# A change to a kernel

A Trainium2 kernel in raw Bass. Each change is traced through the code before it is run; then its result is given, and at the end why.

## The inputs

From the reference program:

~~~python
kernel_name = 'mk_gnn_ffn_d2_gnn_r8_2bf898'
~~~

The reference program's inputs, by name, type and shape:

~~~text
x: float32 [6250, 256]
src: int32 [106250]
dst: int32 [106250]
edge_attr_3: float32 [106250, 3]
L0_gnn_W: float32 [256, 256]
L0_gnn_a_src: float32 [8, 32]
L0_gnn_a_dst: float32 [8, 32]
L0_gnn_edge_W: float32 [256, 3]
L0_gnn_edge_b: float32 [256]
L0_gnn_bias: float32 [256]
L0_ffn_W_fx: float32 [256, 512]
L0_ffn_b_fx: float32 [512]
L0_ffn_W_x: float32 [256, 512]
L0_ffn_b_x: float32 [512]
L0_ffn_W_slice: float32 [64, 64]
L0_ffn_b_slice: float32 [64]
L0_ffn_W_q: float32 [64, 64]
L0_ffn_W_k: float32 [64, 64]
L0_ffn_W_v: float32 [64, 64]
L0_ffn_W_out: float32 [512, 256]
L0_ffn_b_out: float32 [256]
L0_ffn_temperature: float32 [1, 8, 1, 1]
L1_gnn_W_u: float32 [8, 256]
L1_gnn_b_u: float32 [8]
L1_gnn_W_v: float32 [8, 256]
L1_ffn_Wr: float32 [256, 8]
L1_ffn_br: float32 [8]
L1_ffn_ln_g: float32 [8, 256]
L1_ffn_ln_b: float32 [8, 256]
L1_ffn_W1: float32 [8, 256, 1024]
L1_ffn_b1: float32 [8, 1024]
L1_ffn_W2: float32 [8, 1024, 256]
L1_ffn_b2: float32 [8, 256]
~~~

## The kernel

This version passes the check below. Parts that the changes do not touch are left out, as marked.

~~~python
import numpy as np
import concourse.bass as bass
from concourse import mybir
from contextlib import ExitStack
F32 = mybir.dt.float32
BF16 = mybir.dt.bfloat16
I32 = mybir.dt.int32
ALU = mybir.AluOpType
ACT = mybir.ActivationFunctionType
AX = mybir.AxisListType.X
N = 6250
E = 106250
# ... lines 13 to 16 left out
NT = N // P
EP = E // P
Q = 128
QT = -(-N // Q)
NPAD = QT * Q
QL = N - (QT - 1) * Q
C = 4
# ... lines 24 to 27 left out
RW = D + 2 * H
# ... lines 29 to 34 left out
X = 8
HID = 1024
MT = 106
# ... lines 38 to 43 left out
    def link(self, ins, wait=True):
# ... lines 45 to 48 left out
    def wait(self, n=None):
# ... lines 50 to 56 left out
def over(ap, axis, n):
    a = ap.unsqueeze(axis)
    shape = list(a.shape)
    shape[axis] = n
    return a.broadcast_to(shape)
def peeled(eng, n, body):
    body(0, True)
    with eng.Fori(1, n) as u:
# ... lines 65 to 80 left out
class Norm:
# ... lines 82 to 87 left out
    def statistics(self, eng, v, x):
        n = self.unroll
        with eng.Fori(0, self.nt // n) as u:
# ... lines 91 to 104 left out
def sort_nodes(nc, K, ins, dr):
    with ExitStack() as stack:
        m = Mem(nc, stack)
        J, R, RB, W, GT, PG, B = 2, 10, 5, 10, 10, 5, 2
# ... lines 109 to 177 left out
        x_in = m.sem("p_x_in"); e_in = m.sem("p_e_in"); w_in = m.sem("p_w_in"); d_in = m.sem("p_d_in")
# ... lines 179 to 188 left out
        rows0 = dr["rows0"][0:N, :].rearrange("(p t) c -> p t c", t=NT)
        cols = [(a, min(a + 8, NT)) for a in range(0, NT, 8)]
        lanes = (slice(0, PF), slice(PF, P))
        with nc.Block() as block:
            @block.sync
            def _(sp):
                sp.dma_start(dst0[:], ins["dst"].rearrange("(p j e) -> p j e", p=P, j=J)[:, :, 0], allow_slow_non_contiguous=True).then_inc(d_in, 16)
# ... lines 196 to 201 left out
                for l in lanes:
                    sp.dma_start(dr["rec"][0:E, :].rearrange("(p e) c -> p (e c)", p=P)[l, :].bitcast(F32), rec[l, :, :].rearrange("p e c -> p (e c)")).then_inc(rec_out, 16)
                sp.wait_ge(consts, 2)
                sp.dma_start(dr["rec"][E:E + WIN * C, :].rearrange("(o e) c -> o (e c)", o=1).bitcast(F32), zrow[0:1, 0:4 * WIN * C]).then_inc(rec_out, 16)
                sp.dma_start(dr["rows0"][N:NPAD, :], zrow[:]).then_inc(misc_out, 16)
                sp.dma_start(dr["rows1"][N:NPAD, :], zrow[:]).then_inc(misc_out, 16)
                with sp.Fori(0, NT // W) as u:
                    for r in range(W):
                        sp.wait_ge(row_ok, W * u + (r + 1))
                        for l in lanes:
                            sp.dma_start(rows0[l, bass.ds(W * u + r, 1), :].rearrange("p a c -> p (a c)"), row[l, r % RB, :]).then_inc(row_out[r % RB], 16)
# ... lines 213 to 217 left out
            def _(pool):
# ... lines 219 to 225 left out
                pool.iota(padc[:], pattern=[[0, 1]], base=N - QL, channel_multiplier=1, allow_small_or_imprecise_dtypes=True)
# ... lines 227 to 238 left out
                pool.affine_select(out=padc[:], in_=padc[:], compare_op=ALU.is_ge, fill=0.0, base=-QL, pattern=[[0, 1]],
# ... lines 240 to 249 left out
                for t in range(NT):
# ... lines 251 to 254 left out
                    pool.indirect_dma_start(out=drow[:, t % R, :], out_offset=None, in_=dview,
                                            in_offset=bass.IndirectOffsetOnAxis(ap=blk_i[:, t:t + 1], axis=0)
# ... lines 257 to 260 left out
            def _(dve):
# ... lines 262 to 271 left out
                dve.wait_ge(d_in, 16)
# ... lines 273 to 324 left out
                ch.link(v.reduce_sum(posf[:], rank[:], axis=AX))
# ... lines 326 to 341 left out
                v.tensor_copy(K["pt"][:, 0:QT - 1, 0], whole[:, 0, 0:QT - 1])
                v.tensor_scalar(K["pt"][:, QT - 1, 0:1], whole[:, 0, QT - 1:QT], padc[:], None, ALU.add)
                v.tensor_copy(K["rp"][:], whole[:, 1, :])
                dve.wait_ge(dT_ok, 1)
                ch.link(v.reduce_max(dmax[:], pD[0:QT, :], axis=AX))
# ... lines 347 to 455 left out
                                         start=(g == 0 and i == 0), stop=(g == NT // PG - 1 and i == PG - 1))
                    last.then_inc(placed, 1)
                pe.wait_ge(wx_ok, 1)
                turn(0, 0)
                group(0, True, False)
                group(1, False, False)
                group(2, False, False)
                ranks()
                group(3, False, False)
                group(4, False, True)
                for g in range(NT // PG):
                    place(g)
                pe.wait_ge(deg_ok, 1)
                t_.transpose(pD[0:QT, :], K["deg"][:], K["ident"][:]).then_inc(dT_ok, 1)
                pe.wait_ge(cnt_ok, 1)
                t_.matmul(pC[:, 0, 0:QT + 1], cf[:], K["tri"][0:QT, 0:QT + 1], start=True, stop=True)
                t_.matmul(pC[:, 1, 0:QT + 1], wf[:], K["tri"][0:QT, 0:QT + 1], start=True, stop=True)
                t_.matmul(pC[:, 1, QT + 1:QT + 2], none[:], K["ones"][0:QT, 0:1], start=True, stop=True)
                t_.matmul(pC[:, 2, 0:QT], c8[:], K["ident"][0:QT, 0:QT], start=True, stop=True)
                t_.matmul(pD[:, 0:QT], K["ones"][0:QT, :], diag[:], start=True, stop=True).then_inc(pre_ok, 1)
def groups(eng, K):
    return eng.value_load(K["ct"][0:1, QT + 1:QT + 2], min_val=1, max_val=CMAX // 4 - 4)
def windows(nc, K, dr, m, dall):
    T = lambda n: m.sem("x_" + n)
    GT = 7
    GS = QT // GT
    win = m.sb("x_win", [Q, QT, WIN * C, 4], I32)
    idx0 = m.sb("x_idx0", [Q, QT], I32)
    mk = m.sb("x_mk", [Q, GT, WIN * C])
    tailw = m.sb("x_tailw", [Q, WIN * C, 4], I32)
    more = m.sb("x_more", [Q, WIN * C, 4], I32)
    midx = m.sb("x_midx", [Q, 1], I32)
    shift = m.sb("x_shift", [Q, 1])
    kcur = m.sb("x_kcur", [Q, 1])
    left = m.sb("x_left", [Q, 1])
    mmk = m.sb("x_mmk", [Q, WIN * C])
    mdest = m.sb("x_mdest", [1, 1], I32)
    d_in = T("d_in"); idx_ok = T("idx_ok"); win_in = [T(f"win_in{g}") for g in range(GS)]; masked = T("masked")
    put = {"sp": T("put_sp"), "act": T("put_act")}; all_put = T("all_put")
    zeroed = T("zeroed"); tail_ok = T("tail_ok"); tail_out = T("tail_out"); mch = T("mch"); pace = T("pace")
    kset = T("kset"); xch = T("xch"); midx_ok = T("midx_ok"); more_in = T("more_in"); more_ok = T("more_ok"); more_out = T("more_out"); stored = T("stored")
    count = lambda eng: eng.value_load(K["wt"][0:1, QT:QT + 1], min_val=1, max_val=WMAX)
    flat = lambda ap: ap.rearrange("p e c -> p (e c)")
    to_slots = lambda at: dr["slots"][:, bass.ds(at, WIN), :].rearrange("q a c -> q (a c)")
    chunks = win[:].rearrange("q t (w e) c -> q (t w) (e c)", e=C)
    S3 = 3
    def store(eng, who, mine):
        def part(to, of):
            eng.dma_start(dr["slots"][:, bass.ds(to, S3), :], chunks[:, bass.ds(of, S3), :]).then_inc(put[who], 16)
        at = lambda t: eng.value_load(K["ct"][0:1, bass.ds(t, 1)], min_val=0, max_val=CMAX - WIN)
        def heads(g):
            for r in mine:
                t = GT * g + r
                part(at(t), WIN * t)
                part(eng.value_load(K["dc"][0:1, bass.ds(t, 1)], min_val=0, max_val=CMAX + S3 * (QT - 1)), WIN * t + S3)
        def ends(g):
            for r in mine:
                t = GT * g + r
                by = eng.value_load(K["sb"][0:1, bass.ds(t, 1)], min_val=0, max_val=WIN - S3)
                part(at(t) + by, by + WIN * t)
        n = len(mine)
        eng.wait_ge(masked, 1)
        heads(0)
        with eng.Fori(1, GS) as g:
            eng.wait_ge(masked, g + 1)
            eng.sem_inc(pace, 1)
            eng.wait_ge(put[who], 16 * n * (3 * g - 1))
            eng.sem_inc(pace, 1)
            ends(g - 1)
            heads(g)
        eng.wait_ge(put[who], 16 * n * (3 * GS - 1))
        ends(GS - 1)
        eng.wait_ge(put[who], 16 * n * 3 * GS)
    with nc.Block() as block:
        @block.gpsimd
        def _(pool):
            pool.memset(tailw[:], 0).then_inc(zeroed, 1)
            pool.wait_ge(zeroed, 1)
            pool.memset(tailw[:, :, 0], N).then_inc(tail_ok, 1)
            pool.wait_ge(idx_ok, 1)
# ... lines 536 to 550 stand in the diff
            v.tensor_scalar(idx0[:], K["rp"][:], float(E - 1), None, ALU.min).then_inc(idx_ok, 1)
            ch = Chain(dve, mch)
            for g in range(GS):
                ts = slice(g * GT, (g + 1) * GT)
                if g:
                    dve.wait_ge(masked, g)
                ch.link(v.tensor_tensor(mk[:], over(K["iota64"][:, 0:WIN * C], 1, GT), over(K["deg"][:, ts], 2, WIN * C), ALU.is_ge))
                dve.wait_ge(win_in[g], 16 * GT)
                src = win[:, ts, :, 0]
                v.scalar_tensor_tensor(src, mk[:], float(N), src, ALU.mult, ALU.max).then_inc(masked, 1)
            dve.sem_inc(stored, 1)
            t0 = dve.value_load(K["wt"][0:1, QT + 1:QT + 2], min_val=0, max_val=QT - 1)
            with dve.Fori(0, QT - t0) as u:
                t = nc.s_assert_within(u + t0, 0, QT - 1)
                lo = dve.value_load(K["wt"][0:1, bass.ds(t, 1)], min_val=0, max_val=WMAX - 1)
                hi = dve.value_load(K["wt"][0:1, bass.ds(t + 1, 1)], min_val=1, max_val=WMAX)
                tc = bass.ds(t, 1)
                v.memset(kcur[:], float(WIN * C)).then_inc(kset, 1)
                with dve.Fori(lo, hi) as f:
                    dve.wait_ge(kset, u + 1)
                    dve.sem_inc(pace, 1)
                    dve.wait_ge(stored, f + 1)
                    dve.sem_inc(pace, 1)
                    xc = Chain(dve, xch, 6 * f)
                    xc.link(v.tensor_tensor(shift[:], kcur[:], K["cap"][:, tc], ALU.min))
                    v.tensor_scalar(midx[:], K["rp"][:, tc], shift[:], float(E - 1), ALU.add, ALU.min).then_inc(midx_ok, 1)
                    xc.link(v.tensor_tensor(left[:], K["deg"][:, tc], shift[:], ALU.subtract))
                    xc.link(v.tensor_scalar(mmk[:], K["iota64"][:, 0:WIN * C], left[:], float(N), ALU.is_ge, ALU.mult))
                    xc.link(v.scalar_tensor_tensor(mdest[:], shift[0:1, :], 1.0 / C, K["ct"][0:1, tc], ALU.mult, ALU.add))
                    xc.link(v.tensor_scalar(kcur[:], kcur[:], float(WIN * C), None, ALU.add))
                    dve.wait_ge(more_in, 16 * f + 16)
                    dve.sem_inc(pace, 1)
                    xc.link(v.tensor_tensor(more[:, :, 0], more[:, :, 0], mmk[:], ALU.max))
                    dve.sem_inc(more_ok, 1)
        @block.scalar
        def _(act):
            store(act, "act", range(GT // 2))
            act.sem_inc(all_put, 1)
        @block.sync
        def _(sp):
            at = lambda ap: sp.value_load(ap, min_val=0, max_val=CMAX - WIN)
            to = at(K["end"][:])
            sp.wait_ge(tail_ok, 1)
            sp.dma_start(to_slots(to), flat(tailw[:])).then_inc(tail_out, 16)
            store(sp, "sp", range(GT // 2, GT))
            sp.wait_ge(tail_out, 16)
            sp.wait_ge(all_put, 1)
            with sp.Fori(0, count(sp)) as f:
                sp.wait_ge(more_ok, f + 1)
                sp.sem_inc(pace, 1)
                to = at(mdest[:])
                sp.dma_start(to_slots(to), flat(more[:])).then_inc(more_out, 16)
                sp.wait_ge(more_out, 16 * f + 16)
                sp.sem_inc(stored, 1)
def graph(nc, K, ins, dr, layer):
    first_layer = layer == 0
    rows_d, xk = dr[f"rows{layer}"], K["x"]
    L = f"g{layer}_"
    MW = D + H
    with ExitStack() as stack:
        m = Mem(nc, stack)
        if first_layer:
            dall = m.sb(L + "dall", [Q, QT, RW])
            with ExitStack() as s2:
                windows(nc, K, dr, Mem(nc, s2), dall)
        R = 4
        recs = m.sb(L + "recs", [Q, R, REC])
        rows = m.sb(L + "rows", [Q, R, C, RW])
        msg = m.sb(L + "msg", [Q, 2, C, MW])
        al = m.sb(L + "al", [Q, 2, (C + 1) * H])
        dd = m.sb(L + "dd", [Q, 2, (C + 1) * H])
        cs = m.sb(L + "cs", [Q, 2, H])
        accs = m.sb(L + "accs", [Q, 2, MW])
        den = m.sb(L + "den", [Q, H])
        accf = m.sb(L + "accf", [Q, MW])
        pA = m.ps(L + "pA", [Q, 2, 512])
        pp = m.ps(L + "pp", [Q, 512])
        if first_layer:
            LW = HD + 2
            ew = m.sb(L + "ew", [128, C, D])
            prod = m.sb(L + "prod", [Q, 2, C * H, LW])
            recT = m.sb(L + "recT", [128, 2, Q])
            pE = m.ps(L + "pE", [Q, 2, C * D])
            pRT = m.ps(L + "pRT", [REC, 512])
        else:
            sdst = K["sdst"]
            fin = m.sb(L + "fin", [Q, D])
        S = lambda n: m.sem(L + n)
        rec_in = [S(f"rec_in{r}") for r in range(R)]; rows_in = [S(f"rows_in{r}") for r in range(R)]
        rows_ok = S("rows_ok"); w_in = S("w_in"); w_zero = S("w_zero"); pace = S("pace"); cch = S("cch"); fch = S("fch")
# ... lines 641 to 646 stand in the diff
            return (eng.value_load(K["ct"][0:1, bass.ds(t, 1)], min_val=0, max_val=CMAX - 2 * WIN),
                    eng.value_load(K["lt"][0:1, bass.ds(t, 1)], min_val=2, max_val=CMAX - WIN))
        def by_tile(eng, body, end):
            def tile(t, lo, last):
                body(t, lo, True, False, False)
                with eng.Fori(lo + 1, last) as i:
                    body(t, i, False, False, False)
                body(t, last, False, True, isinstance(t, int) and t == QT - 1)
                return last
            tile(0, 0, bounds(eng, 0)[1])
            with eng.Fori(1, QT - 1) as t:
                tile(t, *bounds(eng, t))
            end(tile(QT - 1, *bounds(eng, QT - 1)))
        with nc.Block() as block:
            @block.sync
            def _(sp):
                n2 = groups(sp, K)
                if first_layer:
                    sp.wait_ge(w_zero, 2)
                    for j in range(C):
                        sp.dma_start(ew[4 * j + 1:4 * j + 4, j, :], ins["L0_gnn_edge_WT"]).then_inc(w_in, 16)
                        sp.dma_start(ew[REC:REC + 1, j, :], ins["L0_gnn_edge_b"].unsqueeze(0)).then_inc(w_in, 16)
# ... lines 669 to 685 stand in the diff
                        sp.sem_inc(pace, 1)
                else:
                    for r in range(R):
                        relay(n2 + 1, r)
# ... lines 690 to 707 stand in the diff
                                                    ).then_inc(rows_in[r], 16)
# ... lines 709 to 718 stand in the diff
                t_ = nc.tensor
                n2 = groups(pe, K)
                def transpose(u, r):
                    first = isinstance(u, int) and u == 0 and r == 0
                    u, r = u + r // R, r % R
                    pe.wait_ge(rec_in[r], 16 * u + 16)
                    if not first:
                        pe.sem_inc(pace, 1)
                        pe.wait_ge(recT_ok, 4 * u + r)
                    t_.transpose(pRT[:, 0:Q], recs[:, r, :], K["ident"][:]).then_inc(recT_ps, 1)
                def encode(i, b, early):
                    pe.wait_ge(recT_ok, i + 1)
                    if not early:
                        pe.sem_inc(pace, 1)
                        pe.wait_ge(enc_free, i - 1)
                    for c in range(0, C * D, 512):
                        last = t_.matmul(pE[:, b, c:c + 512], recT[:, b, :], ew[:].rearrange("p c d -> p (c d)")[:, c:c + 512], start=True, stop=True)
                    last.then_inc(enc_ok, 1)
                def aggregate(i, b, first):
                    pe.wait_ge(msg_ok, i + 1)
                    pe.sem_inc(pace, 1)
                    if not first:
                        pe.wait_ge(acc_ok, i)
                        pe.sem_inc(pace, 1)
                    for j in range(C):
                        t_.matmul(pA[:, b, 0:MW], K["ident"][:], msg[:, b, j, :], start=(j == 0), stop=False)
                    pe.wait_ge(acc_ok, i + 1)
                    t_.matmul(pA[:, b, 0:MW], K["ident"][:], accs[:, b, :], start=False, stop=True).then_inc(agg_ok, 1)
                def group(u, first):
                    for r in range(R):
                        i = 4 * u + r
                        if first_layer:
                            encode(i + 2, r % 2, False)
                            transpose(u, r + 3)
                        if not (first and r == 0):
                            aggregate(i - 1, (r - 1) % 2, first and r == 1)
                pe.wait_ge(w_zero, 3)
                t_.matmul(pA[:, 1, 0:MW], K["ident"][:], accs[:, 0, :], start=True, stop=True).then_inc(agg_ok, 1)
                if first_layer:
                    pe.wait_ge(w_in, 32 * C)
                    transpose(0, 0)
                    transpose(0, 1)
                    encode(0, 0, True)
                    transpose(0, 2)
                    encode(1, 1, True)
                peeled(pe, n2 + 2, group)
                aggregate(4 * n2 + 7, 1, False)
            @block.scalar
            def _(act):
                s = nc.scalar
                def record(i, b, early):
                    act.wait_ge(recT_ps, i + 1)
                    act.sem_inc(pace, 1)
                    if not early:
                        act.wait_ge(enc_ok, i - 1)
                        act.sem_inc(pace, 1)
                    s.activation(row_of(recT[0:REC, b, :]) if not isinstance(b, int) else recT[0:REC, b, :], pRT[:, 0:Q], ACT.Copy).then_inc(recT_ok, 1)
                def lanes(t, i, early):
                    act.wait_ge(rows_ok, i + 1)
                    act.sem_inc(pace, 1)
                    if not early:
                        act.wait_ge(dd_ok, i - 1)
                        act.sem_inc(pace, 1)
                    to = prod[:, bass.ds(i % 2, 1), :, :].rearrange("p a (c h) w -> p (a c) h w", h=H)
                    s.activation(to[:, :, :, HD], rows[:, bass.ds(i % R, 1), :, D:D + H].rearrange("p a c w -> p (a c) w"), ACT.Copy)
                    s.activation(to[:, :, :, HD + 1], over(row_of(dall[:, bass.ds(t, 1), D + H:RW]), 1, C), ACT.Copy).then_inc(lane_ok, 1)
                def body(t, i, opens, closes, ends):
                    start = isinstance(i, int) and i == 0
                    b2 = bass.ds(i % 2, 1)
                    act.wait_ge(dd_ok, i + 1)
                    act.sem_inc(pace, 1)
                    if not start:
                        act.wait_ge(agg_ok, i)
                        act.sem_inc(pace, 1)
                    d_ = row_of(dd[:, b2, :])
                    s.activation(by_chunk_head(msg[:, b2, :, :])[:, :, :, HD], d_[:, 0:C * H].rearrange("p (c h) -> p c h", h=H), ACT.Exp)
                    s.activation(pp[:, 0:C * H], d_[:, 0:C * H], ACT.Exp).then_inc(pp_ok, 1)
                    if not opens:
                        s.activation(row_of(cs[:, b2, :]), d_[:, C * H:], ACT.Exp).then_inc(cs_ok, 1)
                    if first_layer and not ends:
                        lanes(t + 1 if closes else t, i + 1, start)
                    if first_layer:
# ... lines 801 to 814 left out
                if first_layer:
# ... lines 816 to 822 left out
            def _(dve):
# ... lines 824 to 826 left out
                if first_layer:
                    v.memset(recT[:], 1.0)
                    v.memset(ew[:], 0.0).then_inc(w_zero, 1)
                v.memset(accs[:], 0.0).then_inc(w_zero, 1 if first_layer else 2)
                dve.wait_ge(w_zero, 3)
                heads = lambda ap: ap.rearrange("p (c h) -> p c h", h=H)
                def products(t, i):
# ... lines 834 to 837 left out
                    v.scalar_tensor_tensor(to, row_of(pE[:, b2, :]).rearrange("p (c h w) -> p c h w", c=C, h=H), 0.0,
                                           over(by_head(row_of(dall[:, bass.ds(t, 1), 0:D])), 1, C), ALU.max, ALU.mult).then_inc(enc_free, 1)
                def messages(i):
# ... lines 841 to 843 left out
                    if first_layer:
# ... lines 845 to 849 left out
                def finish(t, got):
                    fc = Chain(dve, fch, (2 if first_layer else 3) * t)
                    fc.link(v.tensor_scalar(den[:], by_head(got)[:, :, HD], 1e-10, None, ALU.max))
                    fc.link(v.reciprocal(den[:], den[:]))
                    if first_layer:
                        to = row_of(dall[:, bass.ds(t, 1), 0:D])
# ... lines 856 to 860 left out
                def body(t, i, opens, closes, ends):
                    start = isinstance(i, int) and i == 0
# ... lines 863 to 867 left out
                    if first_layer:
# ... lines 869 to 872 left out
                        ch.link(v.reduce_sum(sc, prod[:, b2, :, :].rearrange("p a g w -> p (a g) w"), axis=AX), wait=False)
# ... lines 874 to 883 left out
                    ch.link(v.reduce_max(mnb, alb[:, 0:n * H].rearrange("p (c h) -> p h c", h=H), axis=AX))
                    v.tensor_tensor(heads(row_of(dd[:, b2, :])[:, 0:n * H]), heads(alb[:, 0:n * H]), over(mnb, 1, n), ALU.subtract).then_inc(dd_ok, 1)
                    assert ch.n == NL, ch.n
                    if first_layer and not ends:
                        products(t + 1 if closes else t, i + 1)
                    if closes and not (isinstance(t, int) and t == 0):
# ... lines 890 to 897 left out
                if first_layer:
                    products(0, 0)
                by_tile(dve, body, end)
        if first_layer:
            with nc.Block() as block:
                @block.vector
                def _(dve):
                    dve.wait_ge(x_in, 16 * QT)
                    nc.vector.tensor_tensor(xk[:], xk[:], dall[:, :, 0:D], ALU.add).then_inc(x_ok, 1)
                    dve.wait_ge(x_ok, 1)
def paired(eng, n, body):
    body(0, True, False)
    with eng.Fori(1, n - 1) as u:
        body(u, False, False)
    body(n - 1, False, True)
def slice_ffn(nc, K, ins, dr):
    with ExitStack() as stack:
# ... lines 915 to 929 left out
        with ExitStack() as s2:
            m2 = Mem(nc, s2)
            T = lambda n: m2.sem("f0_" + n)
# ... lines 933 to 993 left out
        with ExitStack() as s2:
            m2 = Mem(nc, s2)
            T = lambda n: m2.sem("f1_" + n)
# ... lines 997 to 1012 left out
            with nc.Block() as block:
# ... lines 1014 to 1019 left out
                def _(sp):
                    sp.wait_ge(zeroed, 2)
                    sp.dma_start(dr["xs"].rearrange("(t p) c -> p t c", p=Q), over(zero[:], 1, MT)).then_inc(z_out, 16)
                    sp.wait_ge(z_out, 16)
                @block.tensor
                def _(pe):
                    t_ = nc.tensor
                    def turn(u, r):
                        pe.wait_ge(xn_ok, W * u + (r + 1))
                        if not (isinstance(u, int) and u == 0 and r == 0):
# ... lines 1030 to 1042 left out
                    def group(u, first, last_group):
                        for r in range(W + 1 if last_group else W):
# ... lines 1045 to 1050 left out
                            q = QL if ends else Q
# ... lines 1052 to 1105 left out
                def _(dve):
                    v = nc.vector
                    v.memset(xn[:, :, D:D + 1], 1.0).then_inc(one, 1)
                    def front(u, r, early):
# ... lines 1110 to 1117 left out
                        ch.link(v.reduce_max(top[:, b, :], g3(lg[:, b, :]), axis=AX))
                        v.tensor_tensor(g3(lg[:, b, :]), g3(lg[:, b, :]), over(top[:, b, :], 2, G), ALU.subtract).then_inc(sub_ok, 1)
                    def back(u, r, early):
# ... lines 1121 to 1124 left out
                        ch.link(v.reduce_sum(den[:, b, :], g3(lg[:, b, :]), axis=AX))
# ... lines 1126 to 1140 left out
        with ExitStack() as s2:
            m2 = Mem(nc, s2)
            T = lambda n: m2.sem("f2_" + n)
# ... lines 1144 to 1163 left out
            with nc.Block() as block:
# ... lines 1165 to 1208 left out
                def _(dve):
# ... lines 1210 to 1227 left out
                    ch.link(v.reduce_max(red[:], g3(pq[:]), axis=AX))
                    v.tensor_tensor(g3(at[:]), g3(pq[:]), over(red[:], 2, G), ALU.subtract).then_inc(exp_in, 1)
                    dve.wait_ge(exp_out, 1)
                    ch.link(v.reduce_sum(red[:], g3(at[:]), axis=AX))
# ... lines 1232 to 1241 left out
        with ExitStack() as s2:
            m2 = Mem(nc, s2)
            T = lambda n: m2.sem("f3_" + n)
# ... lines 1245 to 1258 left out
            with nc.Block() as block:
# ... lines 1260 to 1267 left out
                def _(pool):
# ... lines 1269 to 1277 left out
                    with pool.Fori(1, NU) as u:
# ... lines 1279 to 1281 left out
                    for t in range(QT):
                        q = QL if t == QT - 1 else Q
                        pool.wait_ge(row_ok, t + 1)
                        pool.indirect_dma_start(out=dr["rows1"], out_offset=bass.IndirectOffsetOnAxis(ap=K["pt"][0:q, t, 0:1], axis=0),
                                                in_=row[0:q, t % RB, :], in_offset=None).then_inc(row_out[t % RB], 16)
# ... lines 1287 to 1289 left out
                def _(pe):
# ... lines 1291 to 1302 left out
                    with pe.Fori(1, NU) as u:
# ... lines 1304 to 1353 left out
                def _(dve):
# ... lines 1355 to 1365 left out
                    with dve.Fori(0, NU) as u:
# ... lines 1367 to 1392 left out
def experts(nc, K, ins, dr, out):
    with ExitStack() as stack:
# ... lines 1395 to 1400 left out
        with ExitStack() as s2:
            m2 = Mem(nc, s2)
            T = lambda n: m2.sem("e0_" + n)
# ... lines 1404 to 1429 left out
            own = m2.sb("e0_own", [1, MT, X])
# ... lines 1431 to 1445 left out
            with nc.Block() as block:
# ... lines 1447 to 1454 left out
                def _(pe):
# ... lines 1456 to 1481 left out
                    t_.matmul(pR[:, F:F + X], K["tri"][0:QL, :], both[0:QL, QT - 1, :], start=True, stop=True)
                    t_.matmul(pC[:, 0:F], K["ones"][:], full, start=True, stop=True)
                    t_.matmul(pC[:, F:F + X], K["ones"][0:QL, :], both[0:QL, QT - 1, :], start=True, stop=True).then_inc(r_ok, 1)
# ... lines 1485 to 1528 left out
                def _(dve):
# ... lines 1530 to 1543 left out
                    with dve.Fori(0, NU) as u:
# ... lines 1545 to 1551 left out
                    for k in range(2):
                        ch.link(v.reduce_max(best[k][:], src[:], axis=AX))
# ... lines 1554 to 1567 left out
                    for k in range(2):
                        v.tensor_copy(goals[:, k, :, 0], K["pt"][:, :, 0])
# ... lines 1570 to 1578 left out
                    ch.link(v.reduce_sum(cnt[:], tot[:], axis=AX))
# ... lines 1580 to 1587 left out
                    for k in range(2):
                        ch.link(v.tensor_tensor(tmp[:], rank[:], hot[k][:], ALU.mult))
                        ch.link(v.reduce_sum(posf[:], tmp[:], axis=AX))
# ... lines 1591 to 1604 left out
                    ch.link(v.tensor_tensor(own[:], over(iota_t[:], 2, X), over(ends[0:1, :], 1, MT), ALU.is_ge))
                    ch.link(v.reduce_sum(ownf[:], own[:], axis=AX))
# ... lines 1607 to 1612 left out
                def _(pool):
                    pool.iota(iota_e[:], pattern=[[1, X]], base=0, channel_multiplier=0, allow_small_or_imprecise_dtypes=True).then_inc(iotas, 1)
                    pool.iota(iota_t[:], pattern=[[1, MT]], base=0, channel_multiplier=0, allow_small_or_imprecise_dtypes=True).then_inc(iotas, 1)
                    for t in range(QT):
                        q = QL if t == QT - 1 else Q
                        pool.indirect_dma_start(out=out, out_offset=bass.IndirectOffsetOnAxis(ap=K["pt"][0:q, t, 0:1], axis=0),
                                                in_=x3[0:q, t, :], in_offset=None).then_inc(x_out, 16)
                    def scatter(u, r, q):
# ... lines 1621 to 1624 left out
                        for k in range(2):
                            pool.indirect_dma_start(out=dr["xs"], out_offset=bass.IndirectOffsetOnAxis(ap=idx[r][k][0:q, 0:1], axis=0),
                                                    in_=xrow[0:q, r, k, :], in_offset=None).then_inc(sent[r], 16)
                    with pool.Fori(0, QT // R) as u:
                        for r in range(R):
                            scatter(u, r, Q)
                    scatter(QT // R, 0, QL)
# ... lines 1632 to 1634 left out
        with ExitStack() as s2:
            m2 = Mem(nc, s2)
            T = lambda n: m2.sem("e1_" + n)
# ... lines 1638 to 1657 left out
            def pairs_of_tiles(eng, n, body):
                body(0, True, False)
                with eng.Fori(1, n) as u:
                    body(u, False, False)
                body(n, False, True)
            with nc.Block() as block:
                @block.sync
                def _(sp):
                    def load(u, b):
                        sp.dma_start(xs[:, b, :], dr["xs"].rearrange("(t q) c -> t q c", q=Q)[bass.ds(2 * u + b, 1), :, 0:D].rearrange("a q c -> (a q) c")).then_inc(x_in[b], 16)
                    n = last_pair(sp)
                    load(0, 0)
                    load(0, 1)
                    for e in range(X):
                        sp.dma_start(w2[:, e, :, :], ins["L1_ffn_W2"][e].rearrange("(k p) o -> p k o", p=128)).then_inc(w_in, 16)
                    def step(u, first):
                        for b in range(2):
                            sp.wait_ge(xT_ps, 2 * u + (b + 1))
                            sp.sem_inc(pace, 1)
                            load(u + 1, b)
                    peeled(sp, n, step)
                @block.gpsimd
                def _(pool):
                    n = last_pair(pool)
                    pool.dma_start(goal[:], dr["xs"][:, D:XW].rearrange("(t q) o -> q t o", q=Q), allow_slow_non_contiguous=True).then_inc(goal_in, 16)
                    def add(u, first):
                        for b in range(2):
# ... lines 1685 to 1690 left out
                            pool.indirect_dma_start(out=out, out_offset=bass.IndirectOffsetOnAxis(ap=goal_b[b][:, 0:1], axis=0),
                                                    in_=ys[:, b, :], in_offset=None, bounds_check=N - 1, oob_is_err=False, compute_op=ALU.add).then_inc(y_out, 16)
# ... lines 1693 to 1696 left out
                def _(pe):
# ... lines 1698 to 1700 left out
                    def rows_turn(u, b):
                        t = 2 * u + b
                        pe.wait_ge(x_in[b], 16 * u + 16)
                        if not (isinstance(t, int) and t == 0):
# ... lines 1705 to 1709 left out
                    def hidden(t, b, e):
                        pe.wait_ge(xT_ok, t + 1)
                        if not (isinstance(t, int) and t == 0):
# ... lines 1713 to 1719 left out
                    def units_turn(t, b):
                        pe.wait_ge(g_ok, t + 1)
                        if not (isinstance(t, int) and t == 0):
# ... lines 1723 to 1727 left out
                    def outputs(t, b, e):
                        pe.wait_ge(hT_ok, t + 1)
                        if not (isinstance(t, int) and t < 2):
# ... lines 1731 to 1753 left out
                def _(act):
# ... lines 1755 to 1760 left out
                    def affine(t, b):
                        e = act.value_load(owner[0:1, bass.ds(t, 1)], min_val=0, max_val=X - 1)
                        act.wait_ge(xT_ps, t + 1)
                        if not (isinstance(t, int) and t < 2):
# ... lines 1765 to 1784 left out
                def _(dve):
# ... lines 1786 to 1790 left out
                    def biased(t, b):
                        e = expert(t)
                        dve.wait_ge(h_ok, t + 1)
                        if not (isinstance(t, int) and t < 2):
# ... lines 1795 to 1819 left out
def layouts(inputs):
    T = np.ascontiguousarray
# ... lines 1822 to 1828 left out
def program(nc, ins, out):
    with ExitStack() as stack:
        m = Mem(nc, stack)
        K = {"ident": m.sb("k_ident", [128, 128]), "tri": m.sb("k_tri", [128, 128]), "ones": m.sb("k_ones", [128, 128]),
             "iota64": m.sb("k_iota64", [128, NB]), "pt": m.sb("k_pt", [Q, QT, 4], I32), "rp": m.sb("k_rp", [Q, QT]),
# ... lines 1834 to 1837 left out
        dr = {"rows0": scratch("rows0", (NPAD, RW)), "rows1": scratch("rows1", (NPAD, RW)),
# ... lines 1839 to 1841 left out
        sort_nodes(nc, K, ins, dr)
        K["x"] = m.sb("k_x", [Q, QT, D])
        K["sdst"] = m.sb("k_sdst", [Q, QT, H])
        graph(nc, K, ins, dr, 0)
        slice_ffn(nc, K, ins, dr)
        graph(nc, K, ins, dr, 1)
        experts(nc, K, ins, dr, out)
# ... lines 1849 to 1866 left out
~~~

## The check

Each version is built for the chip and then run in the instruction-level simulator with its race detector on. The run must end, and the outputs must be finite and agree with the reference within bounds. A version can fail by a data race, a semaphore race, a deadlock, NaN or inf, wrong values, a read of memory that it has not written, or a refusal by the build. The simulator fills memory that was never written with NaN and refuses most reads of bytes that still belong to an earlier tile. The race detector takes semaphore waits and drains, with what follows from them, as order. Queue order serves between TensorE's matmuls and transposes, except in the row-tile case below; on another engine it does not order a compute instruction's write after an earlier compute instruction's read, whatever the distance. It also counts as data races, when nothing orders them, two engines on one PSUM bank and 32-partition quadrant, reads included; two matmuls from different row tiles of one tiling mode into one bank and quadrant; and two Pool instructions in which different Q7 cores both read or both write the same 16 partitions, the cores being counted from each operand's start partition. A wait on an engine's compute instruction covers its earlier compute instructions. Most reads of SBUF or PSUM bytes last written under another tensor's name are refused, padding included.

## Change 1, to the kernel above

~~~diff
--- before.py
+++ after.py
@@ -536,15 +536,14 @@
             for t in range(QT):
                 pool.indirect_dma_start(out=flat(win[:, t, :, :]), out_offset=None, in_=dr["rec"],
                                         in_offset=bass.IndirectOffsetOnAxis(ap=idx0[:, t:t + 1], axis=0)).then_inc(win_in[t // GT], 16)
-            for t in range(QT):
-                pool.indirect_dma_start(out=dall[:, t, :], out_offset=None, in_=dr["rows0"],
-                                        in_offset=bass.IndirectOffsetOnAxis(ap=K["pt"][:, t, 0:1], axis=0)).then_inc(d_in, 16)
+            pool.indirect_dma_start(out=dall[:, 0, :], out_offset=None, in_=dr["rows0"],
+                                    in_offset=bass.IndirectOffsetOnAxis(ap=K["pt"][:, 0, 0:1], axis=0)).then_inc(d_in, 16)
             with pool.Fori(0, count(pool)) as f:
                 pool.wait_ge(midx_ok, f + 1)
                 pool.sem_inc(pace, 1)
                 pool.indirect_dma_start(out=flat(more[:]), out_offset=None, in_=dr["rec"],
                                         in_offset=bass.IndirectOffsetOnAxis(ap=midx[:, 0:1], axis=0)).then_inc(more_in, 16)
-            pool.wait_ge(d_in, 16 * QT)
+            pool.wait_ge(d_in, 16)
         @block.vector
         def _(dve):
             v = nc.vector
@@ -641,6 +640,8 @@
         recT_ps = S("recT_ps"); recT_ok = S("recT_ok"); enc_ok = S("enc_ok"); enc_free = S("enc_free"); lane_ok = S("lane_ok")
         dd_ok = S("dd_ok"); pp_ok = S("pp_ok"); cs_ok = S("cs_ok"); msg_ok = S("msg_ok"); acc_ok = S("acc_ok"); agg_ok = S("agg_ok"); x_in = S("x_in"); x_zero = S("x_zero"); x_ok = S("x_ok")
         row_of = lambda ap: ap.rearrange("p a h -> p (a h)")
+        OWN = QT // 2
+        ahead = OWN + 1
         by_head = lambda ap: ap.rearrange("p (h w) -> p h w" if first_layer else "p (w h) -> p h w", h=H)
         by_chunk_head = lambda ap: ap.rearrange("p a c (h w) -> p (a c) h w" if first_layer else "p a c (w h) -> p (a c) h w", h=H)
         def bounds(eng, t):
@@ -669,17 +670,22 @@
                 def load(u, r):
                     sp.dma_start(recs[:, r, :], dr["slots"][:, bass.ds(4 * u + r, 1), :].rearrange("q a c -> q (a c)").bitcast(F32)).then_inc(rec_in[r], 16)
                 def relay(u, r):
-                    sp.wait_ge(rows_in[r], 16 * C * (u + 1))
+                    dests = (min(u + 1, OWN) if isinstance(u, int) else OWN) if first_layer and r % 2 == 0 else 0
+                    sp.wait_ge(rows_in[r], 16 * C * (u + 1) + 16 * dests)
                     sp.sem_inc(rows_ok, 1)
-                for r in range(R):
-                    load(0, r)
-                with sp.Fori(0, n2 + (2 if first_layer else 1)) as u:
+                def step(u):
                     for r in range(R):
                         relay(u, r)
                         if first_layer:
                             sp.wait_ge(recT_ps, 4 * u + (r + 1))
                             sp.sem_inc(pace, 1)
                         load(u + 1, r)
+                for r in range(R):
+                    load(0, r)
+                for u in range(ahead if first_layer else 0):
+                    step(u)
+                with sp.Fori(ahead if first_layer else 0, n2 + (2 if first_layer else 1)) as u:
+                    step(u)
                 if first_layer:
                     for r in range(R):
                         sp.wait_ge(rec_in[r], 16 * (n2 + 3))
@@ -690,18 +696,24 @@
             @block.gpsimd
             def _(pool):
                 n2 = groups(pool, K)
+                def dest(t, r):
+                    pool.indirect_dma_start(out=dall[:, t, :], out_offset=None, in_=rows_d,
+                                            in_offset=bass.IndirectOffsetOnAxis(ap=K["pt"][:, t, 0:1], axis=0)).then_inc(rows_in[r], 16)
                 def own(t, q):
                     pool.indirect_dma_start(out=xk[0:q, t, :], out_offset=None, in_=ins["x"],
                                             in_offset=bass.IndirectOffsetOnAxis(ap=K["pt"][0:q, t, 0:1], axis=0)).then_inc(x_in, 16)
                 def gather(u, first):
                     for r in range(R):
-                        if first_layer and isinstance(u, int) and 4 * u + r < QT:
-                            own(4 * u + r, QL if 4 * u + r == QT - 1 else Q)
                         pool.wait_ge(rec_in[r], 16 * u + 16)
                         pool.sem_inc(pace, 1)
                         if not first:
                             pool.wait_ge(msg_ok, 4 * (u - 1) + (r + 1))
                             pool.sem_inc(pace, 1)
+                        t = (4 * u + r) // 2 if first_layer and isinstance(u, int) else QT
+                        if r % 2 == 0 and t + 1 < QT:
+                            dest(t + 1, r)
+                        if r % 2 == 1 and t < QT:
+                            own(t, QL if t == QT - 1 else Q)
                         for j in range(C):
                             pool.indirect_dma_start(out=rows[:, r, j, :], out_offset=None, in_=rows_d,
                                                     in_offset=bass.IndirectOffsetOnAxis(ap=recs[:, r, 4 * j:4 * j + 1].bitcast(I32), axis=0)
@@ -709,10 +721,9 @@
                 if first_layer:
                     nc.gpsimd.memset(xk[:, QT - 1, :], 0.0).then_inc(x_zero, 1)
                     pool.wait_ge(x_zero, 1)
-                ahead = -(-QT // 4) if first_layer else 1
-                for u in range(ahead):
+                for u in range(ahead if first_layer else 1):
                     gather(u, u == 0)
-                with pool.Fori(ahead, n2 + 2) as u:
+                with pool.Fori(ahead if first_layer else 1, n2 + 2) as u:
                     gather(u, False)
             @block.tensor
             def _(pe):
~~~

### Trace

1. Hunks in order.
 - `windows`, gpsimd: the loop of QT gathers into `dall` becomes one gather of tile 0, and `d_in` falls from 16*QT to 16.
 - `graph`: new constants `OWN` and `ahead`.
 - SP: `relay` adds 16*dests to its wait on `rows_in[r]`. The body becomes `step`, with `ahead` trips peeled for the first layer.
 - Pool: new `dest(t, r)` writes `dall[:, t, :]` and increments `rows_in[r]`. `own` moves after the waits and is spread differently.
 - Pool: the peeled count goes from 13 to `ahead`.

2. Constants. QT = ceil(6250/128) = 49 and QL = 6250 - 6144 = 106. OWN = 24 and ahead = 25, so the peeled groups cover chunks 0..99. The old count was -(-49//4) = 13.

3. Which tiles does `dest` reach? t = (4u+r)//2.
 - u=0: r=0 gives t=0, dest(1,0); r=2 gives t=1, dest(2,2).
 - u=12: r=0 gives dest(25,0); r=2 gives dest(26,2).
 - u=23: dest(47,0) and dest(48,2).
 - u=24: r=0 gives t=48, and 49 < 49 is false; r=2 gives t=49, so none.
 Tiles 1..48 are each fetched once, and tile 0 comes from `windows`. All 49 are written over 128 partitions and RW columns.

4. Which tiles does `own` reach? r=1 gives 2u and r=3 gives 2u+1. u=0 gives 0 and 1, u=23 gives 46 and 47, u=24 gives 48 at r=1 with q = QL, and nothing at r=3. That is 49 transfers, and `dve.wait_ge(x_in, 16 * QT)` is still met exactly. Rows 106..127 of tile 48 come from the memset, and `pool.wait_ge(x_zero, 1)` stands before every gather.

5. Does `relay` count right? `rows_in[0]` after group 0 receives 16 (dest) + 64 = 80. The wait is 64*1 + 16*min(1,24) = 80. Group 23: 64*24 + 16*24 = 1920, and 24 dests have been issued on r=0 and on r=2. Group 24: 64*25 + 384, with no new dest. In the Fori, dests = OWN = 24, so u=25 waits 64*26 + 384. Odd r adds 0, and `own` increments `x_in`, not `rows_in`. In layer 1 the outer condition gives 0, and `relay(n2 + 1, r)` is unchanged in value.

6. Could an increment of a later group meet an earlier wait on `rows_in[r]`? The Trainium skill's DMA page warns that two transfers in flight on one semaphore can fill each other's count. Here the wait asks for the full sum of all transfers issued so far. A transfer of group u+1 on slot r follows `pool.wait_ge(rec_in[r], 16 * u + 16)` with the next u, and that load is issued by SP after `relay(u, r)`. `dest` sits below this wait, so it is gated too. At group 0 all five transfers belong to the same wait. No partial count is consumed.

7. When does ACT read a fetched tile? `lanes(t, i, ...)` waits `rows_ok, i + 1` and reads `dall[:, t, D+H:RW]`. `tile` runs a body for lo and another for last, so each tile takes at least two chunks and tile t starts at i >= 2t. `dest(t)` is issued with chunk 2t-2. `rows_ok` >= 2t+1 means that SP relayed chunks 0..2t in order, the chunk 2t-2 included, and that relay counted the dest. By this bound t=1 starts at chunk 2 at the earliest, dest(1) in chunk 0.

8. When does DVE read it? `products(t + 1, i + 1)` reads `dall[:, t+1, 0:D]` inside body i. PE's `encode` needs only records, not rows. The waits at lines 834 to 837 and 863 to 872 are left out. Body i, however, does `reduce_sum` over `prod[:, b2, :, :]`, whose two lane columns ACT writes with `lane_ok` after `rows_ok` >= i+1. That read precedes `products` in the same body and needs that chain to have been correct. With i closing tile t, i >= 2t+1, while dest(t+1) belongs to chunk 2t. So the dest is covered by one chunk to spare. For t=0, i=1 at least: relay of chunks 0 and 1 is done, and dest(1) was in chunk 0. For t=47, i >= 95 and dest(48) is in chunk 94. This explains why the fetch is one tile early.

9. The first products, `products(0, 0)`, has no earlier lane chain. It reads tile 0, whose gather is completed by `pool.wait_ge(d_in, 16)` before the `windows` block ends, and the sum is exactly 16. No printed line of `windows` reads another tile of `dall`, and no other engine there waits on `d_in`.

10. Writes against writes. `finish` writes `dall[:, t, 0:D]` after tile t has been processed, so after step 8's order. The last block reads all of `dall[:, :, 0:D]` after a block boundary. Can a dest land after finish? It was complete before the tile's products. `dall` is allocated outside `s2`, so the arrays that take over the windows' space do not touch it.

11. Are there enough groups for 25 peeled trips? A chunk carries at most 128*4 = 512 edges, so E = 106250 needs at least 208 chunks. The last body i is about 4*n2+7, so n2+2 >= 52 > 25. `Fori(ahead, n2 + 2)` starts past the declared minimum of 3, but 13 already did, and the actual range is non-empty. SP's peeled 25 plus 25..n2+1 gives the same n2+2 steps, and `load(u+1, r)` reaches n2+2, which matches `16 * (n2 + 3)`. Layer 1 keeps Fori(0, n2+1) and one peeled Pool group; its t = QT blocks both helper calls.

12. Deadlock? `dest` and `own` add no waits. SP waits `recT_ps` 4u+r+1 as before, with integers in the peeled trips. Moving `own` below the `rec_in` and `msg_ok` waits delays only `x_in`, which is waited on after the block. Pool's `msg_ok` gate for u>0 depends on chunk u-1, whose relay is already issued.

13. Legality: `dest` has the form of the removed gather with `rows_d` = `dr["rows0"]`, issued from Pool as the skill asks for indirect DMAs. Names `OWN`, `ahead`, `own`, `dest` do not clash, and no new space is taken.

14. Weighing: the counts, coverage and tile distance all close. The riskiest access is DVE's read of `dall[:, t+1, 0:D]` in `products`. It is closed by `dest(t + 1, r)` at chunk 2t together with the `rows_ok`/`lane_ok` chain of the closing chunk, whose DVE half lies in left-out lines. The forecast is a pass.

Verdict before the run: it passes the check (chance of passing: 88 in 100).

### Result

The version passed the check.

## Why change 1 passed

A near version failed with a semaphore race:

~~~text
SemaphoreRace: Pool (I-4052) increments semaphore 104:g0_rows_in0 from 80 to 96 and is not ordered after SP (I-3389)'s wait for it >= 80, which can be met by Pool (I-3984) (incremented it to 16), Pool (I-3989) (incremented it to 32), Pool (I-3992) (incremented it to 48), Pool (I-3995) (incremented it to 64), Pool (I-3998) (incremented it to 80) and also by Pool (I-3989) (incremented it to 32), Pool (I-3992) (incremented it to 48), Pool (I-3995) (incremented it to 64), Pool (I-3998) (incremented it to 80) and this update: on hardware the wait may pass after either.
~~~

From that version to this one:

~~~diff
--- before.py
+++ after.py
@@ -705,4 +705,9 @@
                 def gather(u, first):
                     for r in range(R):
+                        pool.wait_ge(rec_in[r], 16 * u + 16)
+                        pool.sem_inc(pace, 1)
+                        if not first:
+                            pool.wait_ge(msg_ok, 4 * (u - 1) + (r + 1))
+                            pool.sem_inc(pace, 1)
                         t = (4 * u + r) // 2 if first_layer and isinstance(u, int) else QT
                         if r % 2 == 0 and t + 1 < QT:
@@ -710,9 +715,4 @@
                         if r % 2 == 1 and t < QT:
                             own(t, QL if t == QT - 1 else Q)
-                        pool.wait_ge(rec_in[r], 16 * u + 16)
-                        pool.sem_inc(pace, 1)
-                        if not first:
-                            pool.wait_ge(msg_ok, 4 * (u - 1) + (r + 1))
-                            pool.sem_inc(pace, 1)
                         for j in range(C):
                             pool.indirect_dma_start(out=rows[:, r, j, :], out_offset=None, in_=rows_d,
~~~

The riskiest place is `rows_in[r]` on even slots, which now counts a `dest` transfer beside the C row gathers. In group 0, slot 0 receives 16 + 64 = 80, and SP waits for 80 (`16 * C * (u + 1) + 16 * dests`). The sum is safe only if each transfer of the next group that adds to it is ordered after SP's wait or after the increments that this wait counts.

`pool.wait_ge(rec_in[r], 16 * u + 16)` now stands above `dest(t + 1, r)`. The `rec_in` count for group u+1 needs `load(u + 1, r)`, which SP issues after `relay(u, r)`, so the next `dest` follows the wait.

In the near version the helper calls stood above that wait. The message names Pool I-4052 taking `g0_rows_in0` from 80 to 96, unordered after SP I-3389's wait for >= 80. By the count, I-4052 is likely `dest(3, 0)` of group 1. The wait could be met by its increments in place of one of group 0's five.

The rule comes from the message, and the Trainium skill's DMA page agrees: transfers in flight that share a semaphore can fill each other's count. What the near version would do on a chip was not run.

The trace in hindsight. The forecast was right. Step 6 decided it: it found the `rec_in` wait above `dest` and SP's load after `relay`, the same order that the near version lacked. The counts 80, 1920 and 64*25 + 384 = 1984 hold, as does coverage of tiles 0 to 48.

Step 12 is false in "depends on chunk u-1": `msg_ok, 4 * (u - 1) + (r + 1)` waits for chunk 4*(u-1)+r, in group u-1. The gate still closes.

Step 8 rested on left-out DVE waits, and step 11 on left-out contents of `ct`. The pass shows no fault on either in the simulator.

To carry over. When an extra DMA is made to count on a semaphore that another engine waits on for an exact sum, check that the next round's first increment is ordered after that exact wait or after the increments that it counts, besides checking the sum itself.
